# A change to a kernel

A Trainium2 kernel in Tile. Each change is traced through the code before it is run; then its result is given, and at the end why.

## The inputs

From the reference program:

~~~python
kernel_name = 'mk_prb_d2_jaxref_r4_c920f0'
~~~

The reference program's inputs, by name, type and shape:

~~~text
L0_attn_x: float32 [8, 512, 256]
L0_attn_W_in: float32 [1024, 256]
L0_attn_conv_w: float32 [512, 1, 4]
L0_attn_conv_b: float32 [512]
L0_attn_W_xproj: float32 [48, 512]
L0_attn_W_dt: float32 [512, 16]
L0_attn_b_dt: float32 [512]
L0_attn_A_log: float32 [512, 16]
L0_attn_D_param: float32 [512]
L0_attn_W_out: float32 [256, 512]
L0_ffn_w_gate: float32 [704, 256]
L0_ffn_w_up: float32 [704, 256]
L0_ffn_w_down: float32 [256, 704]
L1_attn_w_qkv: float32 [768, 256]
L1_attn_b_qkv: float32 [768]
L1_attn_w_out: float32 [256, 256]
L1_attn_b_out: float32 [256]
L1_ffn_wqkv: float32 [2, 256, 1536]
L1_ffn_q_scale: float32 [2, 64]
L1_ffn_k_scale: float32 [2, 64]
L1_ffn_wo: float32 [2, 512, 256]
L1_ffn_ln_g: float32 [2, 256]
L1_ffn_ln_b: float32 [2, 256]
L1_ffn_w1: float32 [2, 256, 1364]
L1_ffn_b1: float32 [2, 1364]
L1_ffn_w2: float32 [2, 682, 256]
L1_ffn_b2: float32 [2, 256]
~~~

## The kernel

This version passes the check below. Parts that the changes do not touch are left out, as marked.

~~~python
from contextlib import ExitStack
import concourse.bass as bass
import concourse.tile as tile
from concourse import mybir
from concourse.masks import make_identity
from concourse._compat import with_exitstack
FP = mybir.dt.float32
BF = mybir.dt.bfloat16
AF = mybir.ActivationFunctionType
ALU = mybir.AluOpType
AX = mybir.AxisListType
PSUM = bass.MemoryType.PSUM
DRAM = bass.MemoryType.DRAM
P = 128
NB, L, D = 8, 512, 256
NT = L // P
KC = D // P
DI, NS, DR = 512, 16, 16
NC = DI // P
FI = 704
FB = 88
QB = 16
NI = (FI + P - 1) // P
NH, HD, HP = 16, 16, 32
LH, LD = 8, 64
IN = LH * LD
DEPTH = 2
HID = 682
NHC = (HID + P - 1) // P
EPS = 1e-5
MASKED = -1e30
@with_exitstack
def tile_kernel(ctx: ExitStack, tc: tile.TileContext, a: dict, out: bass.AP):
    nc = tc.nc
    pe, dve, act, pool, sp = nc.tensor, nc.vector, nc.scalar, nc.gpsimd, nc.sync
    flip = [0]
    def evac(dst, src):
        flip[0] ^= 1
        if flip[0]:
            dve.tensor_copy(dst, src)
        else:
            act.copy(dst, src)
    def rsqrt(dst, var, eps):
        act.activation(dst, var, AF.Sqrt, bias=eps)
        dve.reciprocal(dst, dst)
    def layernorm(x, xn, sm):
        st = sm.tile([P, NT, 6], FP, tag="ln_st", name="ln_st")
        mv = sm.tile([P, NT, 2], FP, tag="ln_mv", name="ln_mv")
        rs = sm.tile([P, NT], FP, tag="ln_rs", name="ln_rs")
        for t in range(NT):
            dve.bn_stats(st[:, t, :], x[:, t, :])
            dve.bn_aggr(mv[:, t, :], st[:, t, :])
        rsqrt(rs, mv[:, :, 1], eps_t)
        for t in range(NT):
            dve.tensor_scalar(
                xn[:, t, :], x[:, t, :], mv[:, t, 0:1], rs[:, t : t + 1], ALU.subtract, ALU.mult
            )
    def to_channels(x, dst, ptr, tag="tr"):
        for k in range(KC):
            ps = ptr.tile([P, L], FP, tag=tag, name="ps_tr")
            for t in range(NT):
                pe.transpose(ps[:, t * P : (t + 1) * P], x[:, t, k * P : (k + 1) * P], ident)
            evac(dst[:, k, :], ps)
    def fp4(src, dst, p, f, q, sm):
        n = f // QB
        amax = sm.tile([P, FI // QB], FP, tag="q_amax", name="q_amax")[:p, :n]
        sc = sm.tile([P, FI // QB], FP, tag="q_sc", name="q_sc")[:p, :n]
        r = sm.tile([P, FI // QB], FP, tag="q_r", name="q_r")[:p, :n]
        v = q.tile([P, FI], FP, tag="q_v", name="q_v")[:p, :f]
        m = q.tile([P, FI], BF, tag="q_m", name="q_m")[:p, :f]
        def blocks(x):
            return x.rearrange("p (n b) -> p n b", b=QB)
        def spread(x):
            return x.unsqueeze(2).to_broadcast([p, n, QB])
        dve.tensor_reduce(amax, blocks(src), AX.X, ALU.max, apply_absolute_value=True)
# ... lines 76 to 84 left out
    const = ctx.enter_context(tc.tile_pool(name="const", bufs=1))
    dram = ctx.enter_context(tc.tile_pool(name="dram", bufs=2, space=DRAM))
    ident = const.tile([P, P], FP, name="ident")
    make_identity(nc, ident)
    eps_t = const.tile([P, 1], FP, name="eps_t")
    pool.memset(eps_t, EPS)
    def load(p, src, shape, name, eng=sp):
        t = p.tile(shape, FP, name=name)
        eng.dma_start(t, src)
        return t
    def chunks(w):
        return w.rearrange("(k p) n -> p k n", p=P)
    x1_d = [dram.tile([P, NT, D], FP, tag=f"x1_{b}", bufs=1, name=f"x1_{b}") for b in range(NB)]
    with ExitStack() as s0:
        w0 = s0.enter_context(tc.tile_pool(name="w0", bufs=1))
        w1 = s0.enter_context(tc.tile_pool(name="io0", bufs=2))
        sm = s0.enter_context(tc.tile_pool(name="sm0", bufs=3))
        one = s0.enter_context(tc.tile_pool(name="one0", bufs=1))
        rot = s0.enter_context(tc.tile_pool(name="rot0", bufs=3))
        q = s0.enter_context(tc.tile_pool(name="q0", bufs=2))
        pmm = s0.enter_context(tc.tile_pool(name="pmm0", bufs=4, space=PSUM))
        pda = s0.enter_context(tc.tile_pool(name="pda0", bufs=2, space=PSUM))
        py = s0.enter_context(tc.tile_pool(name="py0", bufs=1, space=PSUM))
        def load_x(b):
            t = w1.tile([P, NT, D], FP, tag="x", name=f"x_{b}")
            sp.dma_start(t, a["x"][b].rearrange("(t p) d -> p t d", p=P))
            return t
# ... lines 112 to 123 left out
        w_g = w0.tile([P, KC, FI], FP, name="w_g")
        w_u = w0.tile([P, KC, FI], FP, name="w_u")
        w_d = w0.tile([P, NI, D], FP, name="w_d")
        for name, dst in (("w_gate", w_g), ("w_up", w_u)):
            src = a[name].rearrange("(j p) d -> p j d", p=FB)
            for j in range(0, FI // FB, 2):
                raw = q.tile([P, FI], FP, tag="q_src", name="q_src")[:FB, : 2 * D]
                act.dma_start(raw.rearrange("p (j d) -> p j d", j=2), src[:, j : j + 2, :])
                fp4(raw, raw, FB, 2 * D, q, sm)
                ps = pmm.tile([P, L], FP, tag="mm", name="ps_w")
# ... lines 134 to 144 left out
        def inner_to_partitions(src, dst):
            for c0, c1 in ((0, 4), (4, NI)):
                ps = pmm.tile([P, L], FP, tag="mm", name="ps_i")
                for c in range(c0, c1):
                    n = min(P, FI - c * P)
                    pe.transpose(ps[:n, (c - c0) * P : (c - c0 + 1) * P], src[:, c * P : c * P + n], ident)
                full = c1 - c0 - (c1 * P > FI)
                evac(dst[:, c0 : c0 + full, :], ps[:, : full * P].rearrange("p (c n) -> p c n", n=P))
                if c0 + full < c1:
                    n = FI - (c1 - 1) * P
                    evac(dst[:n, c1 - 1, :], ps[:n, full * P : (full + 1) * P])
        for r in range(D // P):
            raw = q.tile([P, FI], FP, tag="q_src", name="q_src")
# ... lines 158 to 160 left out
        for b in range(NB):
            x = x_next
            xn = one.tile([P, NT, D], FP, tag="xn", name="xn")
            layernorm(x, xn, sm)
            xt = one.tile([P, KC, L], FP, tag="xt", name="xt")
# ... lines 166 to 168 left out
            u = w1.tile([P, NC, L], FP, tag="u", name="u")
            for c in range(NC):
                ps = pmm.tile([P, L], FP, tag="mm", name="ps_in")
# ... lines 172 to 175 left out
                cv = rot.tile([P, L], FP, tag="t0", name="cv")
# ... lines 177 to 184 left out
            ps = pmm.tile([P, L], FP, tag="mm", name="ps_xp")
# ... lines 186 to 189 left out
            xd = w1.tile([DR + 2 * NS, L], FP, tag="xd", name="xd")
            act.copy(xd, ps[: DR + 2 * NS, :])
            bc_d = dram.tile([2 * NS, L], FP, tag="bc_d", name="bc_d")
            sp.dma_start(bc_d, xd[DR:, :])
            delta = one.tile([P, NC, L], FP, tag="delta", name="delta")
            du = one.tile([P, NC, L], FP, tag="du", name="du")
            for c in range(NC):
                ps = pmm.tile([P, L], FP, tag="mm", name="ps_dt")
                pe.matmul(ps, w_dt[:, c * P : (c + 1) * P], xd[:DR, :], start=True, stop=True)
                e = rot.tile([P, L], FP, tag="t0", name="e")
                w = rot.tile([P, L], FP, tag="t1", name="w")
                act.activation(e, ps, AF.Abs, bias=b_dt[:, c : c + 1])
                act.activation(delta[:, c, :], ps, AF.Relu, bias=b_dt[:, c : c + 1])
                act.activation(e, e, AF.Exp, scale=-1.0)
                dve.tensor_scalar(w, e, 1.0, None, ALU.add)
                dve.scalar_tensor_tensor(e, w, 1.0, e, ALU.subtract, ALU.subtract)
                act.activation(w, w, AF.Ln)
                pool.tensor_tensor(w, w, e, ALU.subtract)
                pool.tensor_tensor(delta[:, c, :], delta[:, c, :], w, ALU.add)
                pool.tensor_tensor(du[:, c, :], delta[:, c, :], u[:, c, :], ALU.mult)
            xs = w1.tile([P, NT, D], FP, tag="xs", name="xs")
            xq = one.tile([P, NT, D], FP, tag="xq", name="xq")
            for t in range(0, NT, 2):
                fp4(
                    xn[:, t : t + 2, :].rearrange("p t d -> p (t d)"),
                    xq[:, t : t + 2, :].rearrange("p t d -> p (t d)"),
                    P, 2 * D, q, sm,
                )
            xqt = one.tile([P, KC, L], FP, tag="xqt", name="xqt")
            to_channels(xq, xqt, pmm, "mm")
            for t in range(NT):
                h = q.tile([P, FI], FP, tag="q_src", name="h")
                n = FI // 2
                for half in range(2):
                    cols = slice(half * n, (half + 1) * n)
                    pg = pmm.tile([P, L], FP, tag="mm", name="ps_g")
# ... lines 226 to 230 left out
                    pu = pmm.tile([P, L], FP, tag="mm", name="ps_u")
                    for k in range(KC):
# ... lines 233 to 235 left out
                        )
                    act.activation(h[:, cols], pg[:, :n], AF.Silu)
                    dve.tensor_tensor(h[:, cols], h[:, cols], pu[:, :n], ALU.mult)
                fp4(h, h, P, FI, q, sm)
                ht = q.tile([P, NI, P], FP, tag="ht", name="ht")
                inner_to_partitions(h, ht)
                ps = pmm.tile([P, L], FP, tag="mm", name="ps_d")
# ... lines 243 to 248 left out
            for c0 in range(0, NC, 2):
                ys = [py.tile([P, L], FP, tag=f"y{i}", name=f"y{i}") for i in range(2)]
                for n in range(NS):
                    bc = rot.tile([P, 2, L], FP, tag="bc", name="bc")
# ... lines 253 to 256 left out
                    for i in range(2):
                        c = c0 + i
                        da = pda.tile([P, L], FP, tag="da", name="da")
                        act.activation(da, delta[:, c, :], AF.Exp, scale=a_neg[:, c, n : n + 1])
                        hh = rot.tile([P, L], FP, tag="h", bufs=4, name="hh")
                        dve.tensor_tensor(hh, du[:, c, :], bc[:, 0, :], ALU.mult)
# ... lines 263 to 265 left out
                for i in range(2):
                    c = c0 + i
                    ps = pmm.tile([P, L], FP, tag="mm", name="ps_z")
                    for k in range(KC):
# ... lines 270 to 273 left out
                    z = rot.tile([P, L], FP, tag="t1", name="z")
                    act.activation(z, ps, AF.Silu)
                    dve.scalar_tensor_tensor(
                        u[:, c, :], u[:, c, :], d_par[:, c : c + 1], ys[i], ALU.mult, ALU.add
                    )
                    pool.tensor_tensor(u[:, c, :], u[:, c, :], z, ALU.mult)
            for t in range(NT):
                ps = pmm.tile([P, L], FP, tag="mm", name="ps_o")
# ... lines 282 to 286 left out
                dve.tensor_tensor(xs[:, t, :], xs[:, t, :], ps[:, :D], ALU.add)
            act.dma_start(x1_d[b], xs)
    with ExitStack() as s1:
        w0 = s1.enter_context(tc.tile_pool(name="w1", bufs=1))
        w1 = s1.enter_context(tc.tile_pool(name="io1", bufs=2))
        sm = s1.enter_context(tc.tile_pool(name="sm1", bufs=3))
        one = s1.enter_context(tc.tile_pool(name="one1", bufs=1))
        rot = s1.enter_context(tc.tile_pool(name="rot1", bufs=2))
        pmm = s1.enter_context(tc.tile_pool(name="pmm1", bufs=6, space=PSUM))
        po = s1.enter_context(tc.tile_pool(name="po1", bufs=2, space=PSUM))
        def load_x1(b):
            t = w1.tile([P, NT, D], FP, tag="x1", name=f"x1s_{b}")
            sp.dma_start(t, x1_d[b])
            return t
        x1_next = load_x1(0)
        def weights(tag, shape, src):
            t = one.tile(shape, FP, tag=tag, name=tag)
            sp.dma_start(t, src)
            return t
        wq = load(w0, chunks(a["wq"]), [P, KC, NH * HP], "wq")
        wk = load(w0, chunks(a["wk"]), [P, KC, NH * HP], "wk")
        wv = load(w0, chunks(a["wv"]), [P, KC, NH * HP], "wv")
        bq = load(w0, a["bq"], [P, 4], "bq")
        bk = load(w0, a["bk"], [P, 4], "bk")
        bv = load(w0, a["bv"].unsqueeze(0).to_broadcast([P, NH * HP]), [P, NH * HP], "bv")
        wao = load(w0, chunks(a["wao"]), [P, KC, D], "wao")
        bsum = load(w0, a["bao"].unsqueeze(0).to_broadcast([P, D]), [P, D], "bsum")
        b2l = rot.tile([P, L], FP, tag="rv", bufs=1, name="b2l")[:, :D]
        sp.dma_start(b2l, a["b2"][DEPTH - 1].unsqueeze(0).to_broadcast([P, D]))
        pool.tensor_tensor(bsum, bsum, b2l, ALU.add)
        nms = [w0.tile([P, 4, P], FP, name=f"nm{i}") for i in range(2)]
        for nm in nms:
            pool.memset(nm, 0.0)
        identb = w0.tile([P, P], BF, name="identb")
        dve.tensor_copy(identb, ident)
        ones = w0.tile([P, P], FP, name="ones")
        pool.memset(ones, 1.0 / D)
        raw = rot.tile([P, L], FP, tag="rv", bufs=1, name="raw_mask")[:, : 2 * P]
        raw = raw.rearrange("p (m n) -> p m n", n=P)
        sp.dma_start(raw, a["mask"].rearrange("m p n -> p m n"))
        msk = [w0.tile([P, 4, P], BF, name=f"mask{w}") for w in range(2)]
# ... lines 328 to 331 left out
        for l in range(DEPTH):
            tab = weights("tab", [P, 4, NT, LD], a["rotary"])
            for i, name in ((0, "q_scale"), (2, "k_scale")):
                qs = sm.tile([P, LD], FP, tag="qs", bufs=2, name="qs")
                sp.dma_start(qs, a[name][l].unsqueeze(0).to_broadcast([P, LD]))
                if i == 0:
                    dve.tensor_scalar(qs, qs, 8.0, None, ALU.mult)
                hd = LD // 2
                for t in range(NT):
# ... lines 341 to 343 left out
            tab_d.append(dram.tile([P, 4, NT, LD], FP, tag=f"tab_{l}", bufs=1, name=f"tab_{l}"))
            sp.dma_start(tab_d[l], tab)
            lng.append(load(w0, a["lng"][l], [P, KC], f"lng{l}"))
            lnb.append(load(w0, a["lnb"][l], [P, KC], f"lnb{l}"))
            b1.append(load(w0, a["b1"][l], [P, 2, NHC], f"b1{l}"))
            b2c.append(load(w0, a["b2c"][l], [P, KC], f"b2c{l}"))
        S0 = 8
        def stream(name):
            s = w1.tile([P, KC, L + S0], FP, tag="s", bufs=4, name=name)
            pool.memset(s[:, 1, S0 - 1 : S0], 0.0)
            return s
        def shifted(s, k, t0=0, n=L):
            at = S0 + t0 - (k == 1)
            return s[:, k, at : at + n]
        def softmax_t(ps, g, nk):
            nm = sm.tile([P, 4], FP, tag="nm", name="nm")
            rs = sm.tile([P, 4], FP, tag="rs", name="rs")
            dve.tensor_reduce(nm[:, :g], ps.rearrange("p (g n) -> p g n", g=g), AX.X, ALU.max, negate=True)
            pr = rot.tile([P, L], FP, tag="prt", bufs=6, name="pr")
            for i in range(g):
                act.activation(
                    pr[:, i * nk : (i + 1) * nk], ps[:, i * nk : (i + 1) * nk], AF.Exp,
                    bias=nm[:, i : i + 1], accum_out=rs[:, i : i + 1],
                )
            dve.reciprocal(rs[:, :g], rs[:, :g])
            for i in range(g):
                dve.tensor_scalar(
                    pr[:, i * nk : (i + 1) * nk], pr[:, i * nk : (i + 1) * nk], rs[:, i : i + 1], None, ALU.mult
                )
            pt = pmm.tile([P, L], FP, tag="mm", name="pt")
            for j in range(4):
                pe.transpose(pt[:, j * P : (j + 1) * P], pr[:, j * P : (j + 1) * P], ident)
            prt = rot.tile([P, L], FP, tag="prt", bufs=6, name="prt")
            evac(prt, pt)
            return prt
        def av(jobs, keys, v, width, o):
            nkt = len(keys)
            for i in range(len(jobs[0][1])):
                for j in range(nkt):
                    for prt, heads in jobs:
                        h = heads[i]
                        r, c = h * width % P, h * width // P
                        pe.matmul(
                            o[r : r + width, c * P : (c + 1) * P],
                            v[:, keys[j], h * width : (h + 1) * width],
                            prt[:, (i * nkt + j) * P : (i * nkt + j + 1) * P],
                            start=(j == 0), stop=(j == nkt - 1),
                        )
        for b in range(NB):
            x1 = x1_next
            xn = one.tile([P, NT, D], FP, tag="xn", name="xn")
            layernorm(x1, xn, sm)
            s = stream("s0")
            to_channels(xn, s[:, :, S0:], pmm, "mm")
            if b + 1 < NB:
                x1_next = load_x1(b + 1)
            qt = one.tile([P, 4, L], FP, tag="bqt", name="qt")
            kt = one.tile([P, 4, L], FP, tag="bkt", name="kt")
            v = one.tile([P, NT, IN], FP, tag="bv", name="v")
            for dst, wt, bias, sc in ((qt, wq, bq, 0.25), (kt, wk, bk, 1.0)):
                for c in range(4):
                    ps = pmm.tile([P, L], FP, tag="mm", name="ps_qk")
                    for k in range(KC):
                        pe.matmul(
                            ps, wt[:, k, c * P : (c + 1) * P], s[:, k, S0:],
                            start=(k == 0), stop=(k == KC - 1),
                        )
                    dve.tensor_scalar(dst[:, c, :], ps, bias[:, c : c + 1], sc, ALU.add, ALU.mult)
            for t in range(NT):
                ps = pmm.tile([P, L], FP, tag="mm", name="ps_v")
                for k in range(KC):
                    pe.matmul(
                        ps, s[:, k, S0 + t * P : S0 + (t + 1) * P], wv[:, k, :],
                        start=(k == 0), stop=(k == KC - 1),
                    )
                dve.tensor_tensor(v[:, t, :], ps, bv, ALU.add)
            def rows(g, n=HP):
                return slice(g * HP, g * HP + n)
            def both(x, j):
                return x.rearrange("p (j n) -> p j n", n=P)[:, 0 : j + 1 : j, :]
            def halves(x, i):
                return x[:, 2 * i * P : 2 * (i + 1) * P].rearrange("p (j n) -> p j n", n=P)
            for w in (1, 2, 3, 0):
                nm = nms[w % 2]
                for c0 in range(0, 4, 1 if w == 0 else 2):
                    banks = [pmm.tile([P, L], FP, tag="mm", name="ps_s") for g in range(4)]
                    for i in range(1 if w == 0 else 2):
                        c = c0 + i
                        for g in range(4):
                            q_ = qt[rows(g, HD), c, w * P : (w + 1) * P]
                            k_ = kt[rows(g, HD), c, :]
                            if w == 0:
                                pe.matmul(banks[g], q_, k_, start=True, stop=True)
                            else:
                                pe.matmul(halves(banks[g], i), q_, both(k_, w), start=True, stop=True)
                    for g in range(4):
                        at = g * HP + HD
                        if w == 0:
                            dve.tensor_reduce(nm[:, c0, at : at + 1], banks[g], AX.X, ALU.max, negate=True)
                        else:
                            dve.tensor_reduce(
                                nm[:, c0 : c0 + 2, at], banks[g].rearrange("p (i n) -> p i n", i=2),
                                AX.X, ALU.max, negate=True,
                            )
                pt = pmm.tile([P, L], FP, tag="mm", name="pt_nm")
                for c in range(4):
                    pe.transpose(pt[:, c * P : (c + 1) * P], nm[:, c, :], ident)
                qw = qt[:, :, w * P : (w + 1) * P]
                dve.tensor_tensor(qw, qw, pt.rearrange("p (c n) -> p c n", n=P), ALU.add)
            ot = one.tile([P, 4, L], FP, tag="bot", name="ot")
            for c0 in (0, 2):
                o = [po.tile([P, L], FP, tag="o", name="o") for i in range(2)]
                for j in range(NT):
                    for c in ((c0, c0 + 1) if j == 0 else (c0,)):
                        banks = [pmm.tile([P, L], FP, tag="mm", name="ps_st") for g in range(4)]
                        heads = [c] if j == 0 else [c, c + 1]
                        for i, c1 in enumerate(heads):
                            for g in range(4):
                                k_ = kt[rows(g), c1, j * P : (j + 1) * P]
                                q_ = qt[rows(g), c1, :]
                                if j == 0:
                                    pe.matmul(banks[g], k_, q_, start=True, stop=True)
                                else:
                                    pe.matmul(halves(banks[g], i), k_, both(q_, j), start=True, stop=True)
                        pts = []
                        for g in range(4):
                            pt = rot.tile([P, L], FP, tag="prt", bufs=6, name="pt_e")
                            act.activation(pt, banks[g], AF.Exp)
                            pts.append(pt)
                        for i, c1 in enumerate(heads):
                            for g in range(4):
                                h = 4 * c1 + g
                                v_ = v[:, j, h * HP : (h + 1) * HP]
                                dst = o[c1 - c0][rows(g), :]
                                if j == 0:
                                    pe.matmul(dst, v_, pts[g], start=True, stop=False)
                                else:
                                    pe.matmul(
                                        both(dst, j), v_, halves(pts[g], i), start=False, stop=(j == NT - 1)
                                    )
                for i in range(2):
                    evac(ot[:, c0 + i, :], o[i])
            for t in range(NT):
                ps = pmm.tile([P, L], FP, tag="mm", name="pt_o")
                for c in range(4):
                    pe.transpose(ps[:, c * P : (c + 1) * P], ot[:, c, t * P : (t + 1) * P], ident)
                ph = ps.rearrange("p (h d) -> p h d", d=HP)
                rs = sm.tile([P, NH], FP, tag="rs", name="rs")
                dve.reciprocal(rs, ph[:, :, HD])
                on = rot.tile([P, D], FP, tag="on", name="on")
# ... lines 494 to 497 left out
                ps = pmm.tile([P, L], FP, tag="mm", name="pt_on")
                for k in range(KC):
                    pe.transpose(ps[:, k * P : (k + 1) * P], on[:, k * P : (k + 1) * P], ident)
                ont = rot.tile([P, KC, P], FP, tag="ot", name="ont")
                evac(ont, ps[:, : KC * P].rearrange("p (k n) -> p k n", n=P))
                ps = pmm.tile([P, L], FP, tag="mm", name="ps_ao")
                for k in range(KC):
                    pe.matmul(ps[:, :D], ont[:, k, :], wao[:, k, :], start=(k == 0), stop=(k == KC - 1))
                dve.tensor_tensor(x1[:, t, :], x1[:, t, :], ps[:, :D], ALU.add)
                pool.tensor_tensor(x1[:, t, :], x1[:, t, :], bsum, ALU.add)
            for l in range(DEPTH):
                wqkv = weights("wqkv", [P, KC, 3 * IN], chunks(a["wqkv"][l]))
                tab = weights("tab", [P, 4, NT, LD], tab_d[l])
                wo = weights("wo", [P, IN // P, D], chunks(a["wo"][l]))
                wf1 = weights("wf1", [P, KC, 2 * HID], chunks(a["wf1"][l]))
                wf2 = weights("wf2", [P, NHC, D], chunks(a["wf2"][l]))
                qt = one.tile([P, IN // P, L], FP, tag="qt", name="lqt")
                kt = one.tile([P, IN // P, L], FP, tag="kt", name="lkt")
                v = one.tile([P, NT, IN], FP, tag="v", name="lv")
                hd = LD // 2
                for t in range(NT):
                    sq = rot.tile([P, 2, LH, LD], FP, tag="sq", bufs=1, name="sq")
                    r1 = rot.tile([P, 2, LH, LD], FP, tag="r1", name="r1")
                    r2 = rot.tile([P, 2, LH, LD], FP, tag="r2", bufs=1, name="r2")
                    for i in range(3):
                        ps = pmm.tile([P, L], FP, tag="mm", name="ps_qkv")
# ... lines 524 to 528 left out
                        if i == 2:
                            act.copy(v[:, t, :], ps)
                            continue
                        ph = ps.rearrange("p (h d) -> p h d", d=LD)
                        def row(at, cols):
                            x = tab[:, 2 * i + at, t, cols]
                            return x.unsqueeze(1).to_broadcast([P, LH, x.shape[1]])
                        act.activation(sq[:, i], ph, AF.Square)
                        dve.tensor_tensor(r1[:, i], ph, row(0, slice(0, LD)), ALU.mult)
                        dve.tensor_tensor(r2[:, i, :, :hd], ph[:, :, hd:], row(1, slice(0, hd)), ALU.mult)
                        dve.tensor_tensor(r2[:, i, :, hd:], ph[:, :, :hd], row(1, slice(hd, LD)), ALU.mult)
                    ss = sm.tile([P, 2 * LH], FP, tag="ss", name="ss")
                    dve.tensor_reduce(ss, sq.rearrange("p i h d -> p (i h) d"), AX.X, ALU.add)
                    act.activation(ss, ss, AF.Sqrt)
                    dve.tensor_scalar(ss, ss, 1e-12, None, ALU.max)
                    dve.reciprocal(ss, ss)
                    pool.tensor_tensor(r1, r1, r2, ALU.add)
                    r1h = r1.rearrange("p i h d -> p (i h) d")
                    pool.tensor_tensor(r1h, r1h, ss.unsqueeze(2).to_broadcast([P, 2 * LH, LD]), ALU.mult)
                    for i, dst in enumerate((qt, kt)):
                        pt = pmm.tile([P, L], FP, tag="mm", name="pt_qk")
                        rf = r1[:, i].rearrange("p h d -> p (h d)")
                        for c in range(IN // P):
                            pe.transpose(pt[:, c * P : (c + 1) * P], rf[:, c * P : (c + 1) * P], ident)
                        evac(
                            dst[:, :, t * P : (t + 1) * P], pt.rearrange("p (c n) -> p c n", n=P)
                        )
                ot = one.tile([P, IN // P, L], FP, tag="lot", name="lot")
                for w in range(NT):
                    keys = [w] if w == 0 else [w - 1, w]
                    nk = len(keys) * P
                    g = L // nk
                    o = po.tile([P, L], FP, tag="o", name="lo")
                    for p in range(LH // g // 2):
                        banks = []
                        for r in range(2):
                            ps = pmm.tile([P, L], FP, tag="mm", name="ps_ls")
                            pe.matmul(ps, identb, msk[min(w, 1)], start=True, stop=False)
                            banks.append((ps, [2 * (g * p + i) + r for i in range(g)]))
                        for i in range(g):
                            for r, (ps, heads) in enumerate(banks):
                                h = heads[i]
                                pe.matmul(
                                    ps[:, i * nk : (i + 1) * nk],
                                    qt[LD * r : LD * (r + 1), h // 2, w * P : (w + 1) * P],
                                    kt[LD * r : LD * (r + 1), h // 2, keys[0] * P : keys[0] * P + nk],
                                    start=False, stop=(i == g - 1),
                                )
                        av([(softmax_t(ps, g, nk), heads) for ps, heads in banks], keys, v, LD, o)
                    evac(ot[:, :, w * P : (w + 1) * P], o.rearrange("p (c n) -> p c n", n=P))
                sa = stream("sa")
                for m in range(KC):
                    ps = pmm.tile([P, L], FP, tag="mm", name="ps_wo")
                    for c in range(IN // P):
                        pe.matmul(
                            ps, wo[:, c, m * P : (m + 1) * P], ot[:, c, :],
                            start=(c == 0), stop=(c == IN // P - 1),
                        )
                    dve.tensor_tensor(sa[:, m, S0:], s[:, m, S0:], ps, ALU.add)
                hn = one.tile([P, KC, L], FP, tag="hn", name="hn")
                pm = pmm.tile([P, L], FP, tag="mm", name="ps_mu")
                for k in range(KC):
                    pe.matmul(pm, ones, shifted(sa, k), start=(k == 0), stop=(k == KC - 1))
                for k in range(KC):
                    dve.tensor_tensor(hn[:, k, :], shifted(sa, k), pm, ALU.subtract)
                pv = pmm.tile([P, L], FP, tag="mm", name="ps_var")
                for k in range(KC):
                    sq2 = rot.tile([P, L], FP, tag="prt", bufs=6, name="sq2")
                    act.activation(sq2, hn[:, k, :], AF.Square)
                    pe.matmul(pv, ones, sq2, start=(k == 0), stop=(k == KC - 1))
                rv = rot.tile([P, L], FP, tag="rv", bufs=1, name="rv")
                act.activation(rv, pv, AF.Ln, bias=eps_t)
                act.activation(rv, rv, AF.Exp, scale=-0.5)
                for k in range(KC):
                    pool.tensor_tensor(hn[:, k, :], hn[:, k, :], rv, ALU.mult)
                    dve.tensor_scalar(
                        hn[:, k, :], hn[:, k, :], lng[l][:, k : k + 1], lnb[l][:, k : k + 1], ALU.mult, ALU.add
                    )
                ht = one.tile([P, NHC, L], FP, tag="ht", name="ht")
                for c in range(NHC):
                    m = min(P, HID - c * P)
                    pa = pmm.tile([P, L], FP, tag="mm", name="ps_a")
                    pg = pmm.tile([P, L], FP, tag="mm", name="ps_g")
                    for dst, off in ((pg, HID), (pa, 0)):
                        for k in range(KC):
                            pe.matmul(
                                dst[:m], wf1[:, k, off + c * P : off + c * P + m], hn[:, k, :],
                                start=(k == 0), stop=(k == KC - 1),
                            )
                    gl = rot.tile([P, L], FP, tag="prt", bufs=6, name="gl")
                    act.activation(gl[:m], pg[:m], AF.Gelu, bias=b1[l][:m, 1, c : c + 1])
                    dve.scalar_tensor_tensor(
                        ht[:m, c, :], pa[:m], b1[l][:m, 0, c : c + 1], gl[:m], ALU.add, ALU.mult
                    )
                if l + 1 < DEPTH:
                    s = stream("sf")
                    for m in range(KC):
                        ps = pmm.tile([P, L], FP, tag="mm", name="ps_w2")
# ... lines 627 to 632 left out
                        dve.scalar_tensor_tensor(
                            s[:, m, S0:], ps, b2c[l][:, m : m + 1], sa[:, m, S0:], ALU.add, ALU.add
                        )
                    continue
                for t in range(NT):
                    cols = slice(t * P, (t + 1) * P)
                    ps = pmm.tile([P, L], FP, tag="mm", name="ps_y")
                    for c in range(NHC):
                        n = min(P, HID - c * P)
                        pe.matmul(ps[:, :D], ht[:n, c, cols], wf2[:n, c, :], start=(c == 0), stop=False)
                    for k in range(KC):
                        pe.matmul(
                            ps[:, k * P : (k + 1) * P], sa[:, k, S0 + t * P : S0 + (t + 1) * P], ident,
                            start=False, stop=(k == KC - 1),
                        )
                    dve.tensor_tensor(x1[:, t, :], x1[:, t, :], ps[:, :D], ALU.add)
                sp.dma_start(out[b].rearrange("(t p) d -> p t d", p=P), x1)
def kernel(**inputs):
    import numpy as np
    import concourse.bacc as bacc
    from concourse.bass_utils import run_bass_kernel_spmd
    f = np.float32
    i = {k: np.asarray(v) for k, v in inputs.items()}
    def cols(x):
        return np.swapaxes(x.reshape(*x.shape[:-1], -1, P), -1, -2)
    def headed(x, pad=0.0):
        y = np.zeros((*x.shape[:-1], NH, HP), f)
        y[..., HD] = pad
        y[..., :HD] = x.reshape(*x.shape[:-1], NH, HD)
        return y.reshape(*x.shape[:-1], NH * HP)
    def padded(x, axis, n):
        pad = [(0, 0)] * x.ndim
        pad[axis] = (0, n - x.shape[axis])
        return np.pad(x, pad)
# ... lines 667 to 669 left out
    freqs = np.tile(tok[:, None] * inv_freq[None, :], 2)
    base = (half + f(0.4 * LD)) / f(1.4 * LD)
    scale = np.tile(base[None, :] ** ((tok - L // 2) / f(P // 2))[:, None], 2)
# ... lines 673 to 675 left out
    rotary = rotary.reshape(4, NT, P, LD).transpose(2, 0, 1, 3)
    r, c = np.arange(P)[:, None], np.arange(P)[None, :]
    mask = np.stack([np.where(c >= r, 0.0, MASKED), np.where(c <= r, 0.0, MASKED)]).astype(f)
    wqkv, bqkv = i["L1_attn_w_qkv"], i["L1_attn_b_qkv"]
# ... lines 680 to 715 left out
    }
    nc = bacc.Bacc("TRN2", target_bir_lowering=False, num_devices=1)
    arrays = {f"in_{k}": np.ascontiguousarray(v) for k, v in arrays.items()}
    aps = {
        k[3:]: nc.dram_tensor(k, v.shape, mybir.dt.from_np(v.dtype), kind="ExternalInput").ap()
        for k, v in arrays.items()
    }
    out = nc.dram_tensor("out_0", (NB, L, D), FP, kind="ExternalOutput").ap()
# ... lines 724 to 728 left out
~~~

## The check

Each version is built for the chip and then run in the instruction-level simulator with its race detector on. The run must end, and the outputs must be finite and agree with the reference within bounds. A version can fail by a data race, a semaphore race, a deadlock, NaN or inf, wrong values, a read of memory that it has not written, or a refusal by the build. The simulator fills memory that was never written with NaN and refuses most reads of bytes that still belong to an earlier tile. Tile gives a tile its slot at its first write; tiles of one tag take their slots in the order in which the code first writes them, while other ready work may be reordered; a deadlock over slots is found when the kernel is built.

## Change 1, to the kernel above

~~~diff
--- before.py
+++ after.py
@@ -293,12 +293,11 @@
         one = s1.enter_context(tc.tile_pool(name="one1", bufs=1))
         rot = s1.enter_context(tc.tile_pool(name="rot1", bufs=2))
         pmm = s1.enter_context(tc.tile_pool(name="pmm1", bufs=6, space=PSUM))
-        po = s1.enter_context(tc.tile_pool(name="po1", bufs=2, space=PSUM))
+        po = s1.enter_context(tc.tile_pool(name="po1", bufs=1, space=PSUM))
         def load_x1(b):
             t = w1.tile([P, NT, D], FP, tag="x1", name=f"x1s_{b}")
             sp.dma_start(t, x1_d[b])
             return t
-        x1_next = load_x1(0)
         def weights(tag, shape, src):
             t = one.tile(shape, FP, tag=tag, name=tag)
             sp.dma_start(t, src)
@@ -348,8 +347,8 @@
             b1.append(load(w0, a["b1"][l], [P, 2, NHC], f"b1{l}"))
             b2c.append(load(w0, a["b2c"][l], [P, KC], f"b2c{l}"))
         S0 = 8
-        def stream(name):
-            s = w1.tile([P, KC, L + S0], FP, tag="s", bufs=4, name=name)
+        def stream(name, tag="s"):
+            s = w1.tile([P, KC, L + S0], FP, tag=tag, name=name)
             pool.memset(s[:, 1, S0 - 1 : S0], 0.0)
             return s
         def shifted(s, k, t0=0, n=L):
@@ -359,7 +358,7 @@
             nm = sm.tile([P, 4], FP, tag="nm", name="nm")
             rs = sm.tile([P, 4], FP, tag="rs", name="rs")
             dve.tensor_reduce(nm[:, :g], ps.rearrange("p (g n) -> p g n", g=g), AX.X, ALU.max, negate=True)
-            pr = rot.tile([P, L], FP, tag="prt", bufs=6, name="pr")
+            pr = rot.tile([P, L], FP, tag="prt", bufs=5, name="pr")
             for i in range(g):
                 act.activation(
                     pr[:, i * nk : (i + 1) * nk], ps[:, i * nk : (i + 1) * nk], AF.Exp,
@@ -373,7 +372,7 @@
             pt = pmm.tile([P, L], FP, tag="mm", name="pt")
             for j in range(4):
                 pe.transpose(pt[:, j * P : (j + 1) * P], pr[:, j * P : (j + 1) * P], ident)
-            prt = rot.tile([P, L], FP, tag="prt", bufs=6, name="prt")
+            prt = rot.tile([P, L], FP, tag="prt", bufs=5, name="prt")
             evac(prt, pt)
             return prt
         def av(jobs, keys, v, width, o):
@@ -389,14 +388,13 @@
                             prt[:, (i * nkt + j) * P : (i * nkt + j + 1) * P],
                             start=(j == 0), stop=(j == nkt - 1),
                         )
-        for b in range(NB):
-            x1 = x1_next
+        def sparse(b):
+            x1 = load_x1(b)
             xn = one.tile([P, NT, D], FP, tag="xn", name="xn")
             layernorm(x1, xn, sm)
-            s = stream("s0")
+            s = stream("s0", "s0")
             to_channels(xn, s[:, :, S0:], pmm, "mm")
-            if b + 1 < NB:
-                x1_next = load_x1(b + 1)
+            yield
             qt = one.tile([P, 4, L], FP, tag="bqt", name="qt")
             kt = one.tile([P, 4, L], FP, tag="bkt", name="kt")
             v = one.tile([P, NT, IN], FP, tag="bv", name="v")
@@ -409,6 +407,7 @@
                             start=(k == 0), stop=(k == KC - 1),
                         )
                     dve.tensor_scalar(dst[:, c, :], ps, bias[:, c : c + 1], sc, ALU.add, ALU.mult)
+                    yield
             for t in range(NT):
                 ps = pmm.tile([P, L], FP, tag="mm", name="ps_v")
                 for k in range(KC):
@@ -417,6 +416,7 @@
                         start=(k == 0), stop=(k == KC - 1),
                     )
                 dve.tensor_tensor(v[:, t, :], ps, bv, ALU.add)
+                yield
             def rows(g, n=HP):
                 return slice(g * HP, g * HP + n)
             def both(x, j):
@@ -445,44 +445,43 @@
                                 nm[:, c0 : c0 + 2, at], banks[g].rearrange("p (i n) -> p i n", i=2),
                                 AX.X, ALU.max, negate=True,
                             )
+                    yield
                 pt = pmm.tile([P, L], FP, tag="mm", name="pt_nm")
                 for c in range(4):
                     pe.transpose(pt[:, c * P : (c + 1) * P], nm[:, c, :], ident)
                 qw = qt[:, :, w * P : (w + 1) * P]
                 dve.tensor_tensor(qw, qw, pt.rearrange("p (c n) -> p c n", n=P), ALU.add)
+                yield
             ot = one.tile([P, 4, L], FP, tag="bot", name="ot")
-            for c0 in (0, 2):
-                o = [po.tile([P, L], FP, tag="o", name="o") for i in range(2)]
-                for j in range(NT):
-                    for c in ((c0, c0 + 1) if j == 0 else (c0,)):
-                        banks = [pmm.tile([P, L], FP, tag="mm", name="ps_st") for g in range(4)]
-                        heads = [c] if j == 0 else [c, c + 1]
-                        for i, c1 in enumerate(heads):
-                            for g in range(4):
-                                k_ = kt[rows(g), c1, j * P : (j + 1) * P]
-                                q_ = qt[rows(g), c1, :]
-                                if j == 0:
-                                    pe.matmul(banks[g], k_, q_, start=True, stop=True)
-                                else:
-                                    pe.matmul(halves(banks[g], i), k_, both(q_, j), start=True, stop=True)
-                        pts = []
+            for c in range(4):
+                o = po.tile([P, L], FP, tag="bo", name="o")
+                for js in ((0,), (1, 2), (3,)):
+                    banks = [pmm.tile([P, L], FP, tag="mm", name="ps_st") for g in range(4)]
+                    n = L if js == (0,) else 2 * P * len(js)
+                    for i, j in enumerate(js):
                         for g in range(4):
-                            pt = rot.tile([P, L], FP, tag="prt", bufs=6, name="pt_e")
-                            act.activation(pt, banks[g], AF.Exp)
-                            pts.append(pt)
-                        for i, c1 in enumerate(heads):
-                            for g in range(4):
-                                h = 4 * c1 + g
-                                v_ = v[:, j, h * HP : (h + 1) * HP]
-                                dst = o[c1 - c0][rows(g), :]
-                                if j == 0:
-                                    pe.matmul(dst, v_, pts[g], start=True, stop=False)
-                                else:
-                                    pe.matmul(
-                                        both(dst, j), v_, halves(pts[g], i), start=False, stop=(j == NT - 1)
-                                    )
-                for i in range(2):
-                    evac(ot[:, c0 + i, :], o[i])
+                            k_ = kt[rows(g), c, j * P : (j + 1) * P]
+                            q_ = qt[rows(g), c, :]
+                            if j == 0:
+                                pe.matmul(banks[g], k_, q_, start=True, stop=True)
+                            else:
+                                pe.matmul(halves(banks[g], i), k_, both(q_, j), start=True, stop=True)
+                    pts = []
+                    for g in range(4):
+                        pt = rot.tile([P, L], FP, tag="pte", bufs=4, name="pt_e")
+                        act.activation(pt[:, :n], banks[g][:, :n], AF.Exp)
+                        pts.append(pt)
+                    for i, j in enumerate(js):
+                        for g in range(4):
+                            h = 4 * c + g
+                            v_ = v[:, j, h * HP : (h + 1) * HP]
+                            dst = o[rows(g), :]
+                            if j == 0:
+                                pe.matmul(dst, v_, pts[g], start=True, stop=False)
+                            else:
+                                pe.matmul(both(dst, j), v_, halves(pts[g], i), start=False, stop=(j == NT - 1))
+                    yield
+                evac(ot[:, c, :], o)
             for t in range(NT):
                 ps = pmm.tile([P, L], FP, tag="mm", name="pt_o")
                 for c in range(4):
@@ -505,6 +504,10 @@
                     pe.matmul(ps[:, :D], ont[:, k, :], wao[:, k, :], start=(k == 0), stop=(k == KC - 1))
                 dve.tensor_tensor(x1[:, t, :], x1[:, t, :], ps[:, :D], ALU.add)
                 pool.tensor_tensor(x1[:, t, :], x1[:, t, :], bsum, ALU.add)
+                yield
+            done[b] = (x1, s)
+        def local(b):
+            x1, s = done.pop(b)
             for l in range(DEPTH):
                 wqkv = weights("wqkv", [P, KC, 3 * IN], chunks(a["wqkv"][l]))
                 tab = weights("tab", [P, 4, NT, LD], tab_d[l])
@@ -545,6 +548,7 @@
                     pool.tensor_tensor(r1, r1, r2, ALU.add)
                     r1h = r1.rearrange("p i h d -> p (i h) d")
                     pool.tensor_tensor(r1h, r1h, ss.unsqueeze(2).to_broadcast([P, 2 * LH, LD]), ALU.mult)
+                    yield
                     for i, dst in enumerate((qt, kt)):
                         pt = pmm.tile([P, L], FP, tag="mm", name="pt_qk")
                         rf = r1[:, i].rearrange("p h d -> p (h d)")
@@ -553,12 +557,13 @@
                         evac(
                             dst[:, :, t * P : (t + 1) * P], pt.rearrange("p (c n) -> p c n", n=P)
                         )
+                    yield
                 ot = one.tile([P, IN // P, L], FP, tag="lot", name="lot")
                 for w in range(NT):
                     keys = [w] if w == 0 else [w - 1, w]
                     nk = len(keys) * P
                     g = L // nk
-                    o = po.tile([P, L], FP, tag="o", name="lo")
+                    o = po.tile([P, L], FP, tag="lo", name="lo")
                     for p in range(LH // g // 2):
                         banks = []
                         for r in range(2):
@@ -575,6 +580,7 @@
                                     start=False, stop=(i == g - 1),
                                 )
                         av([(softmax_t(ps, g, nk), heads) for ps, heads in banks], keys, v, LD, o)
+                        yield
                     evac(ot[:, :, w * P : (w + 1) * P], o.rearrange("p (c n) -> p c n", n=P))
                 sa = stream("sa")
                 for m in range(KC):
@@ -585,6 +591,7 @@
                             start=(c == 0), stop=(c == IN // P - 1),
                         )
                     dve.tensor_tensor(sa[:, m, S0:], s[:, m, S0:], ps, ALU.add)
+                yield
                 hn = one.tile([P, KC, L], FP, tag="hn", name="hn")
                 pm = pmm.tile([P, L], FP, tag="mm", name="ps_mu")
                 for k in range(KC):
@@ -593,7 +600,7 @@
                     dve.tensor_tensor(hn[:, k, :], shifted(sa, k), pm, ALU.subtract)
                 pv = pmm.tile([P, L], FP, tag="mm", name="ps_var")
                 for k in range(KC):
-                    sq2 = rot.tile([P, L], FP, tag="prt", bufs=6, name="sq2")
+                    sq2 = rot.tile([P, L], FP, tag="prt", bufs=5, name="sq2")
                     act.activation(sq2, hn[:, k, :], AF.Square)
                     pe.matmul(pv, ones, sq2, start=(k == 0), stop=(k == KC - 1))
                 rv = rot.tile([P, L], FP, tag="rv", bufs=1, name="rv")
@@ -604,6 +611,7 @@
                     dve.tensor_scalar(
                         hn[:, k, :], hn[:, k, :], lng[l][:, k : k + 1], lnb[l][:, k : k + 1], ALU.mult, ALU.add
                     )
+                yield
                 ht = one.tile([P, NHC, L], FP, tag="ht", name="ht")
                 for c in range(NHC):
                     m = min(P, HID - c * P)
@@ -615,11 +623,12 @@
                                 dst[:m], wf1[:, k, off + c * P : off + c * P + m], hn[:, k, :],
                                 start=(k == 0), stop=(k == KC - 1),
                             )
-                    gl = rot.tile([P, L], FP, tag="prt", bufs=6, name="gl")
+                    gl = rot.tile([P, L], FP, tag="prt", bufs=5, name="gl")
                     act.activation(gl[:m], pg[:m], AF.Gelu, bias=b1[l][:m, 1, c : c + 1])
                     dve.scalar_tensor_tensor(
                         ht[:m, c, :], pa[:m], b1[l][:m, 0, c : c + 1], gl[:m], ALU.add, ALU.mult
                     )
+                    yield
                 if l + 1 < DEPTH:
                     s = stream("sf")
                     for m in range(KC):
@@ -633,6 +642,7 @@
                         dve.scalar_tensor_tensor(
                             s[:, m, S0:], ps, b2c[l][:, m : m + 1], sa[:, m, S0:], ALU.add, ALU.add
                         )
+                    yield
                     continue
                 for t in range(NT):
                     cols = slice(t * P, (t + 1) * P)
@@ -646,7 +656,22 @@
                             start=False, stop=(k == KC - 1),
                         )
                     dve.tensor_tensor(x1[:, t, :], x1[:, t, :], ps[:, :D], ALU.add)
+                    yield
                 sp.dma_start(out[b].rearrange("(t p) d -> p t d", p=P), x1)
+        def beside(main, other, steps, others):
+            at = 0
+            for i, _ in enumerate(main):
+                while other is not None and at * steps < (i + 1) * others:
+                    at += 1
+                    if next(other, main) is main:
+                        other = None
+            for _ in other or ():
+                pass
+        done = {}
+        for _ in sparse(0):
+            pass
+        for b in range(NB):
+            beside(local(b), sparse(b + 1) if b + 1 < NB else None, 51, 43)
 def kernel(**inputs):
     import numpy as np
     import concourse.bacc as bacc
~~~

### Trace

1. The hunks, in order.
- `po` goes from bufs=2 to bufs=1, and `x1_next = load_x1(0)` goes.
- `stream` gains a tag and loses `bufs=4`, so it takes the 2 of `io1`.
- `prt` goes from 6 to 5 slots (pr, prt, sq2, gl).
- The batch loop becomes generator `sparse(b)`, with its own `load_x1(b)`, tag `s0` and yields.
- The sparse attention output loop runs over `c`, js = (0,), (1, 2), (3,), with one PSUM tile of tag `bo` and a new SBUF tag `pte`, bufs=4.
- `done[b]` hands `(x1, s)` to `local(b)`, which gets yields and PSUM tag `lo`.
- `beside` interleaves the two with 51 and 43.

2. PSUM count. `pmm` has tag `mm` with 6 banks; `po` now has `bo` and `lo` with 1 bank each. That is 6 + 2 = 8 banks of 2 KiB. The pools of `s0` closed with its ExitStack. PSUM fits exactly.

3. Is a slot of `mm` held over a yield? In `sparse`, the four `banks` are read by `tensor_reduce` or Exp before the yield; `ps` and `pt` likewise. In `local`, r1 is held over the new yield, but only `local` writes tag `r1` (2 slots). `pt_qk` is evacuated before its yield. For one `av`, two banks plus up to two `pt` tiles make 4 of 6. No wait cycle arises over `mm`.

4. `prt` with 5 slots: the list in `av([...])` makes pr, prt, pr, prt before the matmuls, 4 tiles at most, and the first pr is released by its transposes. The sparse side no longer uses this tag. Five suffice.

5. `pte` with 4 slots: c=0, js=(0,) writes four tiles, which the four matmuls into `o` read; js=(1, 2) reuses them. The next scores need `mm` slots, released by Exp, and Exp needs `pte` slots, released by PE matmuls issued earlier. This makes no cycle.

6. Columns written and read: for js=(0,), n = L = 512. For (1, 2), n = 2*128*2 = 512, with `halves(banks[g], 0)` and `halves(banks[g], 1)` covering 0..255 and 256..511. For (3,), n = 256, and `halves(pts[g], 0)` reads 0..255 only. No unwritten column is read.

7. Accumulation bits. The second half's `start=True` clears the bits of the first half in that bank and quadrants, but not its data, as the Trainium skill's PSUM page states; nothing accumulates there, so the scores survive. In `o`, each g writes quadrant g; j=0 writes all 512 columns with `start=True`, then j = 1, 2, 3 add with `start=False` at blocks 0 and j. `lo` and the `mm` tiles lie in other banks, so interleaving cannot clear those bits.

8. `both(x, j)` takes blocks 0 and j: for j=1 blocks 0, 1; j=3 blocks 0, 3. The stationary k_ and v_ keep their old shapes. The sum over j is the same as before for each chunk c, and `evac(ot[:, c, :], o)` writes all four chunks before `pt_o` reads them.

9. Streams. `s0` has 2 slots: s0(b) is read in layer 0 of `local(b)` while s0(b+1) is written. Tag `s` has 2: sa of layer 0, sf, then sa of layer 1, which takes the slot of the first sa after sf has read it. `x1` has 2 slots; x1(b+2) is loaded in the round of `local(b+1)`, after the store of b is issued. Enough slots for each.

10. Python order. `done` is bound before `sparse(0)` runs. In `beside`, at trip i=0, 0*51 < 43 advances `other` once; at i=1, 51 < 86 advances it again; at i=50 the bound is 51*43, so `at` reaches 43. An exhausted generator returns `main` and sets None, and the tail loop drains the rest. For b=7 `other` is None and `other or ()` is empty. `done[b+1]` exists before `local(b+1)`.

11. SBUF total: `pte` adds 4*2048 = 8192, `prt` gives back 2048, and the streams stay at four slots in all. Growth is 6144 bytes per partition. Do the pools still fit? Bytes, small tiles rounded to 32:
- const: 512 + 32 = 544.
- pool `w1`: wq, wk, wv 12288; bq, bk 64; bv 2048; wao 2048; bsum 1024; nm0, nm1 4096; identb 256; ones 512; masks 2048; lng, lnb, b1, b2c 320. Sum 24704.
- `io1`: x1 2*4096 = 8192; streams 4 * (2*520*4 = 4160) = 16640. Sum 24832.
- `sm1`: ln_st 288, ln_mv 96, ln_rs 96, qs 512, nm 96, rs 192, ss 192. Sum 1472.

12. `one1`, one slot each: tab 4096, xn 4096, bqt, bkt, bv, bot 32768, wqkv 12288, wo 4096, wf1 2*1364*4 = 10912, wf2 6144, qt, kt, v, lot 32768, hn 4096, ht 6*2048 = 12288. Sum 123552. `rot1`: rv 2048, prt 5*2048 = 10240, pte 8192, on 2048, ot 2048, sq 4096, r1 8192, r2 4096. Sum 40960.

13. Total: 544 + 24704 + 24832 + 1472 + 123552 + 40960 = 216064 bytes. The Trainium skill's SBUF page gives 224 KiB active less 16 KiB of DMA descriptor scratch, about 208 KiB = 212992 bytes. The excess is 3072 bytes. The passing version comes to 216064 - 6144 = 209920, under the limit by 3072, which agrees with its having built. The rounding assumed in step 11 affects only a few hundred bytes, and tiles in left-out lines could only add.

14. Can lifetimes save the space? `one1` reserves each tag for as long as the pool lives, and `bqt` and `qt` are separate tags; all the pools of `s1` are open together. Releases within a tag return no bytes to another pool. The excess stands.

15. Weighing: slots, accumulation and generator order close. The space sum does not, and it is met at build, before any instruction runs. The forecast is a refusal for lack of SBUF; the remaining doubt is the exact usable size, since the skill states it as approximate.

Verdict before the run: the build refuses it (chance of passing: 21 in 100).

### Result

The version was refused by the build.

~~~text
ValueError: Not enough space for pool "rot1" with 40 kb per partition, max_allocated=0 in MemoryType.SB. There was 36.84375 kb per partition left
  Pool allocated at kernel.py:294
  line 750, in kernel: tile_kernel(tc, aps, out)
~~~

## Trying a fix

Steps 11 to 13 found this: `rot1` asks 40 kb, step 12's 40960 bytes, with 36.84375 kb left. It lacks 3232 bytes, against 3072 predicted. The line with `tag="pte", bufs=4` sets it off. One slot of `r1` returns 4096; all four `pte` tiles are live together.

~~~diff
--- before.py
+++ after.py
@@ -521,5 +521,5 @@
                 for t in range(NT):
                     sq = rot.tile([P, 2, LH, LD], FP, tag="sq", bufs=1, name="sq")
-                    r1 = rot.tile([P, 2, LH, LD], FP, tag="r1", name="r1")
+                    r1 = rot.tile([P, 2, LH, LD], FP, tag="r1", bufs=1, name="r1")
                     r2 = rot.tile([P, 2, LH, LD], FP, tag="r2", bufs=1, name="r2")
                     for i in range(3):
~~~

`rot1` falls to 36 kb and leaves 0.84375 kb free. Only `local` writes tag `r1`, and although the tile lives over one yield, its last transposes stand before the first write of the next t, so one slot gives a wait and no cycle. PSUM stays at 8 banks, and the generators' other tiles have slots enough. A second fault hidden behind the refused build is the remaining risk. Chance of passing: 90 in 100.

The patched version passed the check.

The run confirms that one `r1` slot frees enough room and that the other new tags, slots and yields pass. It does not test `r1` apart from the rest of the change, and it was not on a chip. The patch cures the fault. It gives up an overlap: the `r1` products of the next t wait for the transposes of this one. `prt` at three slots would also free 4096 bytes.

## Why change 1 failed

The pools of `s1` are open together with `const`, and each reserves its tags times their buffers for as long as it lives, so their sum has to fit one partition. That reservation follows from the `tile_pool` and `tile` lines, and the build enforces it. Before the change `rot1` took 34 KiB (34816 bytes), which fitted the same remainder with 2912 bytes to spare. The growth of 6144 bytes used that up.

On a chip. The build refuses this version, so no program exists and nothing reaches a chip.

The trace in hindsight. The forecast was right, and the cause was the real one. Steps 11 to 13 decided it, with the `rot1` sum exact.

Step 13 is false in two numbers. "The excess is 3072 bytes": the message gives 40960 − 37728 = 3232. The passing version "under the limit by 3072": it is 37728 − 34816 = 2912. The printed tiles leave 37888 for `rot1`, 160 more than the message; the printed text does not place those 160.

The message settles how much was left for `rot1`; it does not show whether the 160 bytes lie in the usable size or in tiles that the count misses. Slots and accumulation were not run in the refused version; the patched version passed with them, `r1` at one slot.

To carry over. When a change adds a tag with its own buffers in a kernel near the SBUF limit, add up every tag of every pool open at once in bytes per partition, and set the growth against the few KiB that the passing version had left.
